# A change to a kernel

A Trainium2 kernel in raw Bass. Each change is traced through the code before it is run; then its result is given, and at the end why.

## The inputs

From the reference program:

~~~python
kernel_name = 'mk_cond_seq_d4_seqx_r4_68aaa9'
~~~

The reference program's inputs, by name, type and shape:

~~~text
x: float32 [16, 256, 256]
cond_256: float32 [16, 64]
fside_BxS_0: float32 [16, 256]
L0_cond_Wd: float32 [128, 256]
L0_cond_bd: float32 [128]
L0_cond_Wu: float32 [256, 128]
L0_cond_bu: float32 [256]
L0_cond_Wdd: float32 [32768, 64]
L0_cond_bdd: float32 [32768]
L0_cond_Wdu: float32 [32768, 64]
L0_cond_bdu: float32 [32768]
L1_cond_weight: float32 [256]
L1_cond_bias: float32 [256]
L1_cond_lin_w: float32 [256, 64]
L1_cond_lin_b: float32 [256]
L2_cond_W_t1: float32 [256, 64]
L2_cond_b_t1: float32 [256]
L2_cond_W_t2: float32 [256, 256]
L2_cond_b_t2: float32 [256]
L2_cond_W_c: float32 [1536, 256]
L2_cond_b_c: float32 [1536]
L2_cond_W_qkv: float32 [768, 256]
L2_cond_b_qkv: float32 [768]
L2_cond_W_o: float32 [256, 256]
L2_cond_b_o: float32 [256]
L2_cond_W_f1: float32 [1024, 256]
L2_cond_b_f1: float32 [1024]
L2_cond_W_f2: float32 [256, 1024]
L2_cond_b_f2: float32 [256]
L3_cond_norm_w: float32 [256, 64]
L3_cond_up_w: float32 [2048, 256]
L3_cond_down_w: float32 [256, 1024]
~~~

## The kernel

This version passes the check below. Parts that the changes do not touch are left out, as marked.

~~~python
from contextlib import ExitStack
import concourse.bass as bass
from concourse import mybir
F32 = mybir.dt.float32
F32R = mybir.dt.float32r
BF16 = mybir.dt.bfloat16
ALU = mybir.AluOpType
ACT = mybir.ActivationFunctionType
AX = mybir.AxisListType
P = 128
NB = 16
L = 256
D = 256
BN = 128
HC = 64
NH = 16
DH = D // NH
FF = 1024
RT = L // P
KT = D // P
FT = FF // P
NCH = 16
CHC = BN * D // NCH
QTS = 4
HALF = 512
DELTA = 0.1
EPS_LN = 1e-5
EPS_RMS = 1e-6
Q_MIN = 1e-5
ROUND = 1.5 * 2.0 ** 23
KQ = 3 * DH
KM = KQ + 2
PE_A = ["down", "up", "ht", "q", "k", "v"]
PE_S = [f"s{u}" for u in range(NH)]
PE_M = [f"m{g}" for g in range(4)]
# ... lines 36 to 46 stand in the diff
DVE_M = [f"{part}{g}" for g in range(4) for part in ("hi", "lo")]
DVE_O = ["rec0", "norm0", "rec1", "norm1"]
DVE_C = ["gate1", "st0", "st1", "ag0", "ag1", "n0", "n1", "gate2"]
DVE_D = ["h0", "h1", "amax0", "step0", "inv0", "back0", "ra0", "rb0",
         "h2", "h3", "amax1", "step1", "inv1", "back1", "ra1", "rb1", "y0", "y1"]
POOL_A = ["xbu", "ve0", "rs0", "w2", "x1", "xr", "ve1", "rs1", "lo"]
POOL_C = ["x2", "xr", "ve", "rs", "lo", "x3"]
POOL_D = ["ve", "rs", "lo"]
def at(steps, name, b):
    return b * len(steps) + (steps.index(name) + 1)
# ... lines 57 to 71 stand in the diff
    "POOL": """
        A.down A.up C.proj C.ln A.lna C.ht A.ln A.ht C.g3 C.xt""".split(),
  },
  "one": {
    "SP": """
        B.m0 A.load B.m1 B.m2 B.m3 A.k""".split(),
    "PE": """
        A.down A.up B.s0 B.s1 B.s2 B.s3 B.m0 B.s4 B.s5 B.s6 B.s7 A.ht B.m1 B.t0 B.s8 B.t1 B.s9 A.q B.t2 B.s10 B.o0 B.t3
        B.s11 B.o1 A.k B.t4 B.m2 B.t5 B.o2 B.s12 B.o3 A.v B.t6 B.o4 B.s13 B.t7 B.o5 B.s14 B.o6 B.o7 B.s15 B.t8 B.m3 B.t9
        B.t10 B.o8 B.t11 B.o9 B.t12 B.o10 B.t13 B.t14 B.o11 B.t15 B.o12 B.o13 B.o14 B.o15""".split(),
    "ACT": """
        A.down A.ht B.t0 B.t1 A.q B.t2 B.t3 B.t4 A.k B.t5 A.v B.t6 B.t7 B.t8 B.t9 B.t10 B.t11 B.t12 B.t13 B.t14 B.t15""".split(),
    "DVE": """
        A.up B.s0 B.s1 A.lna B.s2 B.s3 B.m0 A.ln B.s4 B.s5 A.lnb B.s6 B.s7 B.m1 B.s8 B.s9 B.s10 B.s11 B.m2 A.q B.s12 A.k
        B.s13 B.s14 A.cur B.s15 B.o7 B.m3 B.o15""".split(),
    "POOL": """
        A.down A.up A.lna A.ln A.ht""".split(),
  },
  "two": {
    "SP": """
        C.ot B.m0 A.load B.m1 B.m2 B.m3 A.k""".split(),
    "PE": """
        A.down C.ot A.up C.proj B.s0 B.s1 B.s2 B.s3 B.m0 C.ht B.s4 B.s5 C.f0 B.s6 B.s7 C.f1 C.f2 A.ht B.m1 B.s8 C.f3 B.t0
        B.s9 A.q B.t1 B.t2 B.s10 B.o0 B.t3 B.s11 A.k B.m2 B.t4 B.o1 B.o2 B.o3 B.t5 B.s12 A.v B.t6 B.s13 B.o4 C.g0 B.o5 B.t7
        B.o6 B.s14 B.o7 B.t8 B.s15 C.g1 B.t9 B.m3 B.t10 B.o8 B.o9 C.g2 B.t11 B.t12 B.o10 B.o11 B.t13 C.g3 B.o12 B.o13 B.t14
        B.t15 C.xt B.o14 B.o15""".split(),
    "ACT": """
        A.down C.ot C.ht C.f0 C.f1 A.ht C.f2 C.f3 B.t0 B.t1 B.t2 B.t3 A.q B.t4 A.k B.t5 B.t6 A.v B.t7 B.t8 B.t9 B.t10 B.t11
        B.t12 B.t13 B.t14 B.t15 C.xt""".split(),
    "DVE": """
        A.up C.proj B.s0 B.s1 B.s2 C.ln A.lna B.s3 C.lnb B.m0 A.ln B.s4 B.s5 A.lnb B.s6 B.s7 B.m1 B.s8 B.s9 B.s10 B.s11 B.m2
        A.q A.k B.s12 B.s13 B.s14 A.cur B.o7 B.s15 B.m3 C.g3 B.o15""".split(),
    "POOL": """
        A.down A.up C.proj C.ln A.lna A.ln C.ht A.ht C.g3 C.xt""".split(),
# ... lines 106 to 120 stand in the diff
    "POOL": """
        C.proj C.ln C.ht C.g3 C.xt""".split(),
  },
}
OWN_ORDER = {1: "one", 2: "two", NB: "drain"}
def order(slices, a, b, c, d):
    on = {"A": a, "B": b, "C": c, "D": d}
    out = []
    for name in slices:
        what = name[2:].rstrip("0123456789")
        if on[name[0]]:
            out.append((name[0], what, int(name[2 + len(what):] or 0)))
    return out
def cond_seq_kernel(nc, xT, x, hyper, base, cols, k64, rows, w_qkv, w_o, w_f1, w_f2, w_up, w_down, out,
                    rows_scratch, cur_scratch, qk_scratch):
    ctx = ExitStack()
    with ctx:
        def sb(name, shape, dt):
            return ctx.enter_context(nc.sbuf_tensor(name, shape, dt))
        def sem(name):
            return ctx.enter_context(nc.semaphore(name))
        wqkv_hi = sb("wqkv_hi", [P, KT, 3 * D], F32R)
        wqkv_lo_at = nc.sbuf_base
        wqkv_lo = sb("wqkv_lo", [P, KT, 3 * D], F32R)
        wf1_hi = sb("wf1_hi", [P, KT, FF], F32R)
        wf1_lo_at = nc.sbuf_base
        wf1_lo = sb("wf1_lo", [P, KT, FF], F32R)
# ... lines 148 to 151 left out
        wf2 = sb("wf2", [P, FT, D], F32)
        wq3 = sb("wq3", [P, FT, D], BF16)
# ... lines 154 to 157 left out
        identb = sb("identb", [P, P], BF16)
# ... lines 159 to 187 left out
        mvA = sb("mvA", [P, RT, 2], F32)
        rsA = sb("rsA", [P, 2, RT], F32)
        nmax = sb("nmax", [P, 2, 8], F32)
        m_hi = sb("m_hi", [8, 2, P], F32R)
        m_lo = sb("m_lo", [8, 2, P], F32R)
        Pr = sb("Pr", [P, 3, 2 * L], F32)
        rec = sb("rec", [P, RT, 8], F32)
        o_t = sb("o_t", [P, RT, D], F32)
        oT = sb("oT", [P, KT, L], F32)
        xc = sb("xc", [P, RT, D], F32)
        xcr = sb("xcr", [P, RT, D], F32)
        stC = sb("stC", [P, RT, 6], F32)
        mvC = sb("mvC", [P, RT, 2], F32)
        rsC = sb("rsC", [P, 2, RT], F32)
        hC = sb("hC", [P, KT, L], F32)
        hC_hi = sb("hC_hi", [P, KT, L], F32R)
        hC_lo = sb("hC_lo", [P, KT, L], F32R)
        G = sb("G", [P, FT, L], F32)
        x3 = sb("x3", [P, 2, RT, D], F32)
        hD = sb("hD", [P, KT, L], F32)
        hD_hi = sb("hD_hi", [P, KT, L], F32R)
        hD_lo = sb("hD_lo", [P, KT, L], F32R)
        sq = sb("sq", [P, D], F32)
        gl_at = nc.sbuf_base
        gl = sb("gl", [P, 2, HALF], F32)
        hd = sb("hd", [P, FF], F32)
        ssD = sb("ssD", [P, RT], F32)
# ... lines 215 to 221 stand in the diff
            t = nc.alloc_sbuf_tensor_at(name, shape, dt, offset=stage_at)
            stage_at += 4 * words
            return t
        hyp = staged("hyp", [P, 4, CHC], F32, 4 * CHC)
        gen = staged("gen", [2 * NB, 4, CHC], F32, 4 * CHC)
        wc = staged("wc", [P, KT, 6 * D], F32, KT * 6 * D)
        base_t = staged("base_t", [P, 2, 2, D], F32, 4 * D)
        condbd = staged("condbd", [P, 2 * NB], F32, 2 * NB)
        c64 = staged("c64", [HC, NB + 3 * D], F32, NB + 3 * D)
        wt2 = staged("wt2", [P, KT, D], F32, KT * D)
        side = staged("side", [P, KT, NB], F32, KT * NB)
        zb = staged("zb", [P, 4, KT, NB], F32, 4 * KT * NB)
        s1 = staged("s1", [P, KT, NB], F32, KT * NB)
        s2 = staged("s2", [P, KT, NB], F32, KT * NB)
        assert stage_at <= nc.sbuf_base, (stage_at, nc.sbuf_base)
        row_t = nc.alloc_sbuf_tensor_at("row_t", [NB, 8 * D], F32, offset=wup_lo_at)
        tb = nc.alloc_sbuf_tensor_at("tb", [NB, 8, D], F32, offset=wup_lo_at + 32 * D)
        wqkv_raw = nc.alloc_sbuf_tensor_at("wqkv_raw", [P, KT * 3 * D], F32, offset=wqkv_lo_at)
        wf1_raw = nc.alloc_sbuf_tensor_at("wf1_raw", [P, KT * FF], F32, offset=wf1_lo_at)
        wup_raw = nc.alloc_sbuf_tensor_at("wup_raw", [P, KT * 2 * FF], F32, offset=wup_lo_at)
        wdn_raw = nc.alloc_sbuf_tensor_at("wdn_raw", [P, FT * D], F32, offset=gl_at)
        bank = [ctx.enter_context(nc.psum_tensor(f"bank{i}", [P, HALF], F32)) for i in range(8)]
        F_BANK = [bank[5], bank[1], bank[2], bank[5]]
        S_BANK = [bank[3 * (u % 2)] if u < 8 else bank[0] for u in range(NH)]
        pe_a, pe_s, pe_m, pe_t, pe_o, pe_c, pe_d = (sem(f"pe_{s}") for s in "asmtocd")
        act_a, act_t, act_c, act_d = (sem(f"act_{s}") for s in "atcd")
        dve_a, dve_s, dve_m, dve_o, dve_c, dve_d = (sem(f"dve_{s}") for s in "asmocd")
        pool_a, pool_c, pool_d = (sem(f"pool_{s}") for s in "acd")
        xT_in, x_in, cur_in, tA_in, tC_in = (sem(f"{s}_in") for s in ("xT", "x", "cur", "tA", "tC"))
        qh_out, ql_out, kh_out, kl_out = (sem(f"{s}_out") for s in ("qh", "ql", "kh", "kl"))
# ... lines 252 to 257 stand in the diff
        small_in, k64_in, side_in, row_in, wt2_in, wc_in, cond_in, base_in = (
            sem(f"{s}_in") for s in ("small", "k64", "side", "row", "wt2", "wc", "cond", "base"))
        wqkv_in, wo_in, wf1_in, wup_in, wf2_in, wdn_in = (sem(f"{s}_in") for s in ("wqkv", "wo", "wf1", "wup", "wf2", "wdn"))
        act_w, dve_w, pe_w, prep, zero = sem("act_w"), sem("dve_w"), sem("pe_w"), sem("prep"), sem("zero")
        cur_ready = sem("cur_ready")
        pre_pe, pre_act, ones_set = sem("pre_pe"), sem("pre_act"), sem("ones_set")
        rows_out, cond_clear = sem("rows_out"), sem("cond_clear")
        block = ctx.enter_context(nc.Block())
        PREP = ["z1", "d1", "r1", "s1", "z2a", "z2", "d2", "r2", "s2", "mod", "scale3", "tbl", "a12", "co",
                "tb1", "tb2", "c", "a1co", "a2bf", "w2", "identb"]
        PRE_PE = ["t1", "t2", "mod", "s3", "tb", "a12", "co"]
        ACT_W = ["qkv", "f1", "up"]
        DVE_W = ["base", "qkv", "f1", "up", "wabs", "mean", "inv", "wround", "wclip", "wq"]
        def turns(eng, body, engine, before={}):
            full = ORDERS["full"][engine]
            def alone(t):
                slices = order(ORDERS[OWN_ORDER.get(t, "full")][engine], t < NB, 1 <= t <= NB, 2 <= t <= NB + 1, t >= 3)
                if (t, None) in before:
                    before[t, None]()
                first = 0
                for k, one in enumerate(slices):
                    if (t, one) in before:
                        body(t, t % 2, slices[first:k])
                        before[t, one]()
                        first = k
                body(t, t % 2, slices[first:])
            for t in range(4):
                alone(t)
# ... lines 286 to 290 left out
        def past(eng, sem_, steps, name, b, back):
            if not isinstance(b, int) or b >= back:
                eng.wait_ge(sem_, at(steps, name, b - back))
        @block.sync
        def _(sp):
# ... lines 296 to 322 left out
                    generated(i, s)
            sp.dma_start(base_t[:, :, :, :].rearrange("p a b c -> p (a b c)"), base).then_inc(base_in, 16)
            sp.wait_ge(prep, PREP.index("a2bf") + 1)
            sp.dma_start(rows_scratch, tb[:, 0:5, :]).then_inc(rows_out, 16)
            def load_rows(b):
                sp.dma_start(xT_t[:, :, :], xT[bass.ds(b, 1)].rearrange("o p a b -> (o p) a b")).then_inc(xT_in, 16)
                sp.dma_start(x_t[:, :, :], x[bass.ds(b, 1)].rearrange("o p a b -> (o p) a b")).then_inc(x_in, 16)
            def load_weights(b):
                sp.dma_start(cur[:, :].rearrange("p (s n) -> p s n", s=2),
                             cur_scratch[:, bass.ds(b, 1)].rearrange("s o p n -> (o p) s n")).then_inc(cur_in, 16)
                sp.dma_start(tA[:, :, :].rearrange("p a b -> p (a b)"),
                             rows_scratch[bass.ds(b, 1), 0:2, :].rearrange("o a b -> o (a b)").to_broadcast([P, 2 * D])).then_inc(tA_in, 16)
            load_rows(0)
            for s in range(4):
                generated(NCH // 4 - 1, s)
            sp.wait_ge(rows_out, 16)
            for s in range(4):
                sp.wait_ge(gen_out[s], 16 * (NCH // 4))
            load_weights(0)
            sp.dma_start(wqkv_raw[:, :], w_qkv).then_inc(wqkv_in, 16)
            sp.wait_ge(prep, len(PREP))
            sp.dma_start(wf1_raw[:, :], w_f1).then_inc(wf1_in, 16)
            sp.dma_start(wup_raw[:, :], w_up).then_inc(wup_in, 16)
            def late_weights():
                sp.dma_start(wf2[:, :, :].rearrange("p k n -> p (k n)"), w_f2).then_inc(wf2_in, 16)
                sp.dma_start(wdn_raw[:, :], w_down).then_inc(wdn_in, 16)
            def turn(t, par, slices):
                a, b, c = t, t - 1, t - 2
# ... lines 351 to 356 stand in the diff
                        for parts, ready_hi, ready_lo, outs, w in (
                                ((q_hi, q_lo), "qhi1", "qlo1", (qh_out, ql_out), 0),
                                ((k_hi, k_lo), "khi1", "klo1", (kh_out, kl_out), 2)):
                            sp.wait_ge(act_a, at(ACT_A, ready_hi, a))
                            sp.dma_start(qk_scratch[w], parts[0][:, :, :].rearrange("p a b -> p (a b)").bitcast(F32)).then_inc(outs[0], 16)
                            sp.wait_ge(dve_a, at(DVE_A, ready_lo, a))
                            sp.dma_start(qk_scratch[w + 1], parts[1][:, :, :].rearrange("p a b -> p (a b)").bitcast(F32)).then_inc(outs[1], 16)
                        for outs, dst, srcs, arrived in (((qh_out, ql_out), Qp, (0, 0, 1), qp_in), ((kh_out, kl_out), Kp, (2, 3, 2), kp_in)):
                            sp.wait_ge(outs[0], 16 * a + 16)
                            sp.wait_ge(outs[1], 16 * a + 16)
                            if not isinstance(a, int) or a >= 2:
                                sp.wait_ge(pe_t, at(PE_T, "t15", a - 2))
                            for half in range(2):
                                for r, w in enumerate(srcs):
                                    sp.dma_start(
                                        dst[64 * half + DH * r:64 * half + DH * (r + 1), par, :, :].rearrange("d (j c) n -> d j (c n)", j=4).bitcast(F32),
                                        qk_scratch[w, 64 * half:64 * half + 64, :].rearrange("(j d) n -> d j n", j=4)).then_inc(arrived, 16)
                    elif (stage, what) == ("B", "m"):
                        sp.wait_ge(dve_m, at(DVE_M, f"lo{n}", b))
                        for half in range(2):
                            for row, part in ((KQ, m_hi), (KQ + 1, m_lo)):
                                src = part[4 * half:4 * half + 4, n % 2, :]
                                sp.dma_start(Qp[64 * half + row:64 * half + row + 1, 1 - par, 2 * n:2 * n + 2, :].bitcast(F32),
                                             src.bitcast(F32)).then_inc(mx_in[n], 16)
                    elif (stage, what) == ("A", "load"):
                        if not isinstance(t, int) or t + 1 < NB:
                            sp.wait_ge(pe_a, xT_used)
                            sp.wait_ge(pool_a, x_read)
                            sp.wait_ge(dve_a, x_used)
                            load_weights(upcoming)
                            load_rows(upcoming)
                    elif (stage, what) == ("C", "ot"):
                        past(sp, dve_c, DVE_C, "gate2", c, 1)
# ... lines 390 to 395 stand in the diff
            turns(sp, turn, "SP", {(1, None): late_weights})
            for r in range(RT):
                sp.wait_ge(y_out[r], 16 * NB)
        @block.tensor
        def _(pe):
            def three(dst, lhs, rhs, first, last):
                for i, (l, r) in enumerate(((lhs[0], rhs[0]), (lhs[1], rhs[0]), (lhs[0], rhs[1]))):
                    mm = pe.matmul(dst, l, r, start=first and i == 0, stop=last and i == 2)
                return mm
            def generate(i, s):
                pe.wait_ge(hyp_in[s], i * 16 + 16)
                for q in range(QTS):
                    if not isinstance(i, int) or i or s:
                        pe.wait_ge(gen_act if q % 2 == 0 else gen_dve, i * 8 + (2 * s + q // 2 - 1))
                    pe.matmul(bank[q][0:2 * NB, :], condbd[:, :], hyp[:, s, q * HALF:(q + 1) * HALF], start=True, stop=True).then_inc(hyp_mm, 1)
            pe.wait_ge(k64_in, 16)
            for m in range(KT):
                mm = pe.matmul(bank[4][:, m * NB:(m + 1) * NB], c64[:, NB + m * P:NB + (m + 1) * P], c64[:, 0:NB], start=True, stop=True)
            mm.then_inc(pre_pe, 1)
            pe.wait_ge(cond_in, 32)
            generate(0, 0)
            pe.wait_ge(wt2_in, 16)
            pe.wait_ge(prep, PREP.index("s1") + 1)
            for m in range(KT):
                for k in range(KT):
                    mm = pe.matmul(bank[5][:, m * NB:(m + 1) * NB], wt2[:, k, m * P:(m + 1) * P], s1[:, k, :], start=k == 0, stop=k == KT - 1)
            mm.then_inc(pre_pe, 1)
            generate(0, 1)
            pe.wait_ge(wc_in, 16)
            pe.wait_ge(prep, PREP.index("s2") + 1)
# ... lines 426 to 439 left out
            pe.wait_ge(prep, PREP.index("mod") + 1)
# ... lines 441 to 447 left out
            pe.wait_ge(prep, len(PREP))
            def with_qkv():
                pe.wait_ge(dve_w, at(DVE_W, "qkv", 0))
            def with_f1():
                pe.wait_ge(dve_w, at(DVE_W, "f1", 0))
# ... lines 453 to 458 left out
            def turn(t, par, slices):
                a, b, c, d = t, t - 1, t - 2, t - 3
                with_c = any(s[0] == "C" for s in slices)
# ... lines 462 to 550 left out
                def c_ot():
                    pe.wait_ge(dve_o, at(DVE_O, "norm1", c))
                    past(pe, dve_c, DVE_C, "gate2", c, 1)
                    if isinstance(c, int) and c == 0:
# ... lines 555 to 559 left out
                def c_proj():
                    pe.wait_ge(act_c, at(ACT_C, "ot", c))
# ... lines 562 to 571 left out
                def c_f(n):
                    if n == 0:
                        pe.wait_ge(pool_c, at(POOL_C, "lo", c))
                    if n == 3:
                        pe.wait_ge(act_c, at(ACT_C, "gelu1", c))
# ... lines 577 to 579 left out
                                       (hC_hi[:, k, :], hC_lo[:, k, :]), k == 0, k == KT - 1)
                    mm.then_inc(pe_c, 1)
                def c_g(n):
                    r = n // 2
                    if n == 0:
                        pe.wait_ge(act_c, at(ACT_C, "gelu7", c))
                        if not isinstance(a, int) or a < NB:
                            pe.wait_ge(dve_a, at(DVE_A, "klo1", a))
                    for k in range(4 * (n % 2), 4 * (n % 2) + 4):
                        mm = pe.matmul(bank[5][:, r * D:(r + 1) * D], G[:, k, r * P:(r + 1) * P], wf2[:, k, :], start=k == 0, stop=k == FT - 1)
                    if n == 3:
                        mm.then_inc(pe_c, 1)
                def c_xt():
                    pe.wait_ge(pool_c, at(POOL_C, "x3", c))
                    past(pe, dve_d, DVE_D, "y1", c, 1)
                    for k in range(KT):
                        for r in range(RT):
                            mm = pe.transpose(bank[6][:, k * L + r * P:k * L + (r + 1) * P], x3[:, par, r, k * P:(k + 1) * P], ident)
                    mm.then_inc(pe_d, 1)
                def d_u(n):
                    r, col = n // 2, (n % 2) * HALF
                    if n == 0:
                        pe.wait_ge(pool_d, at(POOL_D, "lo", d))
                    else:
                        pe.wait_ge(act_d, at(ACT_D, f"gelu{n - 1}", d))
                    lhs = [(hD_hi[:, k, r * P:(r + 1) * P], hD_lo[:, k, r * P:(r + 1) * P]) for k in range(KT)]
                    for k in range(KT):
                        c0 = FF + col
# ... lines 608 to 632 stand in the diff
                        {"down": a_down, "up": a_up, "ht": a_ht, "q": a_q, "k": a_k, "v": a_v}[what]()
                    elif stage == "B":
                        {"s": b_s, "m": b_m, "t": b_t, "o": b_o}[what](n)
                    elif stage == "C" and what in ("ot", "proj", "ht", "xt"):
# ... lines 637 to 644 stand in the diff
            def generated(i, s):
                if not isinstance(i, int):
                    act.wait_ge(gen_out[s], i * 16)
                for q in (0, 2):
                    act.wait_ge(hyp_mm, i * (4 * QTS) + (QTS * s + q + 1))
                    act.activation(gen[:, s, q * HALF:(q + 1) * HALF], bank[q][0:2 * NB, :], ACT.Copy).then_inc(gen_act, 1)
            act.wait_ge(prep, PREP.index("z1") + 1)
            act.activation(zb[:, 1], zb[:, 0], ACT.Exp, scale=-1.0).then_inc(pre_act, 1)
            generated(0, 0)
            act.wait_ge(prep, PREP.index("z2") + 1)
            act.activation(zb[:, 3], zb[:, 2], ACT.Exp, scale=-1.0).then_inc(pre_act, 1)
            generated(0, 1)
            generated(0, 2)
            act.wait_ge(prep, PREP.index("tbl") + 1)
            act.activation(tb[:, 6, :], tb[:, 5, :], ACT.Tanh).then_inc(pre_act, 1)
            generated(0, 3)
            def high_part(hi, raw, arrived):
                act.wait_ge(arrived, 16)
                act.activation(hi[:, :, :].rearrange("p k n -> p (k n)"), raw[:, :], ACT.Copy).then_inc(act_w, 1)
            with act.Fori(1, NCH // 4) as i:
                for s in range(4):
                    generated(i, s)
            act.wait_ge(rows_out, 16)
            act.wait_ge(prep, len(PREP))
            for s in range(4):
                act.wait_ge(gen_out[s], 16 * (NCH // 4))
            def qkv_weights():
# ... lines 672 to 675 left out
            def turn(t, par, slices):
# ... lines 677 to 685 left out
                def a_ht():
                    act.wait_ge(pe_a, at(PE_A, "ht", a))
                    past(act, pool_a, POOL_A, "lo", a, 1)
                    modulate(hA, bank[4], 0, a, act_a)
                    act.wait_ge(act_a, at(ACT_A, "ev1", a))
                    past(act, pe_a, PE_A, "v", a, 1)
                    act.activation(hA_hi[:, :, :], hA[:, :, :], ACT.Copy).then_inc(act_a, 1)
                def a_parts(what, src, dst, bias, outs):
                    act.wait_ge(pe_a, at(PE_A, what, a))
                    if not isinstance(a, int) or a >= 1:
# ... lines 696 to 698 left out
                def a_v():
                    act.wait_ge(pe_a, at(PE_A, "v", a))
                    past(act, pe_o, PE_O, "o15", a, 2)
                    act.activation(Va[:, par, :, :, 0:DH], bank[4][:, :].rearrange("p (r h e) -> p r h e", r=RT, h=NH),
                                   ACT.Copy).then_inc(act_a, 1)
                def b_t(h):
# ... lines 705 to 707 left out
                    else:
                        past(act, pe_o, PE_O, "o15", b, 1)
                    act.activation(Pr[:, h % 3, :], bank[1 + h % 2][:, :], ACT.Exp, scale=DH ** -0.5).then_inc(act_t, 1)
                def c_ot():
                    act.wait_ge(pe_c, at(PE_C, "ot", c))
                    past(act, pe_c, PE_C, "proj", c, 1)
                    act.activation(oT[:, :, :].rearrange("p k n -> p (k n)"), bank[5][:, :], ACT.Copy).then_inc(act_c, 1)
                def c_ht():
                    act.wait_ge(pe_c, at(PE_C, "ht", c))
                    past(act, pool_c, POOL_C, "lo", c, 1)
                    modulate(hC, bank[5], 4, c, act_c)
                    act.wait_ge(act_c, at(ACT_C, "ev1", c))
                    past(act, pe_c, PE_C, "f3", c, 1)
                    act.activation(hC_hi[:, :, :], hC[:, :, :], ACT.Copy).then_inc(act_c, 1)
                def c_f(n):
                    act.wait_ge(pe_c, at(PE_C, f"f{n}", c))
                    past(act, pe_c, PE_C, "y", c, 1)
                    for m in (2 * n, 2 * n + 1):
                        act.activation(G[:, m, :], F_BANK[n][:, (m % 2) * L:(m % 2 + 1) * L], ACT.Gelu_apprx_tanh,
                                       bias=bf1[:, m:m + 1]).then_inc(act_c, 1)
                def c_xt():
                    act.wait_ge(pool_c, at(POOL_C, "x3", c))
                    for r in range(RT):
                        if r:
                            act.wait_ge(act_d, at(ACT_D, "sq0", c))
                        else:
                            past(act, pool_d, POOL_D, "ve", c, 1)
                            past(act, act_d, ACT_D, "sq1", c, 1)
                        act.activation(sq[:, :], x3[:, par, r, :], ACT.Square, scale=D ** -0.5, accum_out=ssD[:, r:r + 1]).then_inc(act_d, 1)
                    act.wait_ge(pe_d, at(PE_D, "xt", c))
                    past(act, pool_d, POOL_D, "lo", c, 1)
                    for k in range(KT):
                        act.activation(hD[:, k, :], bank[6][:, k * L:(k + 1) * L], ACT.Copy, scale=scale3[:, k, bass.ds(c, 1)]).then_inc(act_d, 1)
                    act.wait_ge(act_d, at(ACT_D, "ev1", c))
                    past(act, pe_d, PE_D, "v3", c, 1)
                    act.activation(hD_hi[:, :, :], hD[:, :, :], ACT.Copy).then_inc(act_d, 1)
                def d_u(n):
                    act.wait_ge(pe_d, at(PE_D, f"g{n}", d))
                    if n == 0:
                        act.wait_ge(pool_d, at(POOL_D, "rs", d))
                    if n >= 2:
                        act.wait_ge(dve_d, at(DVE_D, f"h{n - 2}", d))
# ... lines 750 to 762 stand in the diff
                            a_down()
                        elif what == "ht":
                            a_ht()
                        elif what == "q":
                            a_parts("q", bank[4], q_hi, bq, qh_out)
                        elif what == "k":
                            a_parts("k", bank[5], k_hi, bk, kh_out)
                        elif what == "v":
                            a_v()
                    elif stage == "B" and what == "t":
                        b_t(n)
                    elif stage == "C":
                        if what == "ot":
                            c_ot()
                        elif what == "ht":
                            c_ht()
                        elif what == "f":
                            c_f(n)
                        elif what == "xt":
                            c_xt()
# ... lines 783 to 790 stand in the diff
            def bcast(col, n):
                return col.unsqueeze(2).to_broadcast([P, col.shape[1], n])
            def z(i):
                return zb[:, i]
            done = [0]
            def step(ins):
                ins.then_inc(prep, 1)
                done[0] += 1
            def after_last():
                dve.wait_ge(prep, done[0])
            def generated(i, s):
                if not isinstance(i, int):
                    dve.wait_ge(gen_out[s], i * 16)
                for q in (1, 3):
                    dve.wait_ge(hyp_mm, i * (4 * QTS) + (QTS * s + q + 1))
                    dve.tensor_copy(gen[:, s, q * HALF:(q + 1) * HALF], bank[q][0:2 * NB, :]).then_inc(gen_dve, 1)
            mm4 = bank[4][:, 0:KT * NB].rearrange("p (k n) -> p k n", k=KT)
            mm5 = bank[5][:, 0:KT * NB].rearrange("p (k n) -> p k n", k=KT)
            dve.wait_ge(small_in, 16)
            dve.wait_ge(pre_pe, 1)
            step(dve.tensor_tensor(z(0), mm4, bcast(bt1, NB), ALU.add))
            dve.wait_ge(pre_act, 1)
            step(dve.tensor_scalar(z(1), z(1), 1.0, None, ALU.add))
            after_last()
            step(dve.reciprocal(z(1), z(1)))
            after_last()
            step(dve.tensor_tensor(s1[:, :, :], z(0), z(1), ALU.mult))
            generated(0, 0)
# ... lines 819 to 853 left out
            step(dve.tensor_copy(identb[:, :], ident))
            assert done[0] == len(PREP)
# ... lines 856 to 858 left out
            def low_part(hi, lo, raw, step_):
                dve.wait_ge(act_w, at(ACT_W, step_, 0))
                dve.tensor_tensor(lo[:, :, :].rearrange("p k n -> p (k n)"), raw[:, :],
                                  hi[:, :, :].rearrange("p k n -> p (k n)").bitcast(F32), ALU.subtract).then_inc(dve_w, 1)
# ... lines 863 to 865 left out
            dve.wait_ge(prep, len(PREP))
# ... lines 867 to 877 left out
            def late_weights():
                low_part(wf1_hi, wf1_lo, wf1_raw, "f1")
# ... lines 880 to 882 left out
            def ternary():
# ... lines 884 to 892 left out
                dve.tensor_scalar(wq3[:, :, :].rearrange("p k n -> p (k n)"), dwn, -1.0, None, ALU.max).then_inc(dve_w, 1)
            def turn(t, par, slices):
                a, b, c, d = t, t - 1, t - 2, t - 3
                def stats(src, st, mv, sem_, steps, names, batch):
                    values = [at(steps, names[r], batch) for r in range(RT)]
                    values = [v if isinstance(v, int) else dve.to_reg(v) for v in values]
                    for r in range(RT):
                        dve.bn_stats(st[:, r, :], src[:, r, :]).then_inc(sem_, 1)
                    for r in range(RT):
                        dve.wait_ge(prep, len(PREP))
# ... lines 903 to 908 left out
                def a_up():
                    dve.wait_ge(pe_a, at(PE_A, "up", a))
                    dve.wait_ge(pool_a, at(POOL_A, "xbu", a))
                    past(dve, pe_a, PE_A, "ht", a, 1)
# ... lines 913 to 926 left out
                def a_parts(what, src, hi, lo, bias, outs):
                    dve.wait_ge(act_a, at(ACT_A, f"{what}hi1", a))
                    if not isinstance(a, int) or a >= 1:
                        dve.wait_ge(outs, 16 * a)
                    for m in range(2):
                        dve.scalar_tensor_tensor(lo[:, m, :], src[:, m * L:(m + 1) * L], bias[:, m:m + 1], hi[:, m, :].bitcast(F32),
# ... lines 933 to 943 left out
                def b_m(g):
# ... lines 945 to 947 left out
                    elif not isinstance(b, int) or b >= 1:
                        dve.wait_ge(mx_in[g + 2], 64 * b)
                    dve.tensor_copy(m_hi[:, g % 2, :], bank[0][0:8, 0:P]).then_inc(dve_m, 1)
                    dve.wait_ge(dve_m, at(DVE_M, f"hi{g}", b))
                    dve.tensor_tensor(m_lo[:, g % 2, :], bank[0][0:8, 0:P], m_hi[:, g % 2, :].bitcast(F32), ALU.subtract).then_inc(dve_m, 1)
                def b_o(h):
# ... lines 954 to 959 left out
                    else:
                        past(dve, dve_o, DVE_O, "norm1", b, 1)
                        past(dve, pe_c, PE_C, "ot", b, 1)
# ... lines 963 to 970 left out
                def c_proj():
                    dve.wait_ge(pe_c, at(PE_C, "proj", c))
                    dve.wait_ge(tC_in, 16 * c + 16)
                    past(dve, pe_c, PE_C, "ht", c, 1)
# ... lines 975 to 982 left out
                    dve.wait_ge(pool_c, at(POOL_C, "xr", c))
                    normalise(xc, mvC, rsC, dve_c)
                def c_g(n):
                    if n != 3:
                        return
                    dve.wait_ge(pe_c, at(PE_C, "y", c))
                    past(dve, dve_d, DVE_D, "y1", c, 2)
                    dve.tensor_tensor(x3[:, par, :, :], bank[5][:, :].rearrange("p (r n) -> p r n", r=RT), over_rows(tC[:, 1, :]),
                                      ALU.mult).then_inc(dve_c, 1)
                def d_u(n):
                    dve.wait_ge(pe_d, at(PE_D, f"v{n}", d))
                    dve.wait_ge(act_d, at(ACT_D, f"gelu{n}", d))
                    if n == 2:
                        dve.wait_ge(dve_d, at(DVE_D, "rb0", d))
                    elif n == 0:
                        past(dve, dve_d, DVE_D, "rb1", d, 1)
                    dve.scalar_tensor_tensor(hd[:, (n % 2) * HALF:(n % 2 + 1) * HALF], bank[7][:, :], rsD[:, 1, n // 2:n // 2 + 1],
                                             gl[:, n % 2, :], ALU.mult, ALU.mult).then_inc(dve_d, 1)
                def d_quant(r):
                    top, size, inv, back = (am[:, r, i:i + 1] for i in range(4))
                    dve.wait_ge(dve_d, at(DVE_D, f"h{2 * r + 1}", d))
                    dve.tensor_reduce(top, hd[:, :], AX.X, ALU.max, apply_absolute_value=True).then_inc(dve_d, 1)
                    dve.wait_ge(dve_d, at(DVE_D, f"amax{r}", d))
                    dve.tensor_scalar(size, top, Q_MIN, 1.0 / 127.0, ALU.max, ALU.mult).then_inc(dve_d, 1)
                    dve.wait_ge(dve_d, at(DVE_D, f"step{r}", d))
                    dve.reciprocal(inv, size).then_inc(dve_d, 1)
                    dve.tensor_tensor(back, size, wmean[:, 0:1], ALU.mult).then_inc(dve_d, 1)
# ... lines 1010 to 1016 stand in the diff
                    dve.wait_ge(dve_d, at(DVE_D, f"back{r}", d))
                    if not isinstance(d, int) or d >= 1:
                        dve.wait_ge(y_out[r], 16 * d)
                    dve.scalar_tensor_tensor(ys[:, r, :], bank[6][:, 0:D], am[:, r, 3:4], x3[:, 1 - par, r, :], ALU.mult, ALU.add).then_inc(dve_d, 1)
                for stage, what, n in slices:
                    if stage == "A":
                        if what == "up":
                            a_up()
                        elif what == "lna":
                            a_n0()
                        elif what == "ln":
                            a_ln()
                        elif what == "lnb":
                            a_n1()
                        elif what == "cur":
                            if not isinstance(t, int) or t + 1 < NB:
                                combine(t + 1)
                        elif what == "q":
                            a_parts("q", bank[4], q_hi, q_lo, bq, ql_out)
                        elif what == "k":
                            a_parts("k", bank[5], k_hi, k_lo, bk, kl_out)
                    elif stage == "B":
                        if what == "s":
                            b_s(n)
                        elif what == "m":
                            b_m(n)
                        elif what == "o":
                            b_o(n)
                    elif stage == "C":
# ... lines 1046 to 1053 left out
                    else:
                        if what == "u":
                            d_u(n)
                        elif what == "quant":
                            d_quant(n)
                        elif what == "y":
                            d_y(n)
            turns(dve, turn, "DVE", {(0, ("A", "ln", 0)): qkv_weights, (1, ("B", "o", 15)): late_weights, (2, ("B", "o", 15)): ternary})
        @block.gpsimd
        def _(pool):
# ... lines 1064 to 1073 left out
            pool.wait_ge(prep, len(PREP))
# ... lines 1075 to 1078 left out
            def turn(t, par, slices):
# ... lines 1080 to 1105 left out
                def low_part(lo, full, hi, sem_):
                    pool.tensor_tensor(lo[:, :, :], full[:, :, :], hi[:, :, :].bitcast(F32), ALU.subtract).then_inc(sem_, 1)
                def a_ht():
                    pool.wait_ge(act_a, at(ACT_A, "hi", a))
                    past(pool, pe_a, PE_A, "v", a, 1)
                    low_part(hA_lo, hA, hA_hi, pool_a)
                def c_ht():
                    pool.wait_ge(act_c, at(ACT_C, "hi", c))
                    past(pool, pe_c, PE_C, "f3", c, 1)
# ... lines 1115 to 1130 left out
                def c_xt():
                    pool.wait_ge(act_d, at(ACT_D, "sq1", c))
                    past(pool, act_d, ACT_D, "gelu3", c, 1)
                    past(pool, dve_d, DVE_D, "h3", c, 1)
                    rstd(ssD[:, :], rsD, eps_rms, pool_d, POOL_D, "ve", c)
                    pool.wait_ge(act_d, at(ACT_D, "hi", c))
                    past(pool, pe_d, PE_D, "v3", c, 1)
                    low_part(hD_lo, hD, hD_hi, pool_d)
                for stage, what, n in slices:
                    if stage == "A":
# ... lines 1141 to 1148 left out
                        elif what == "ht":
                            a_ht()
                    elif stage == "C":
# ... lines 1152 to 1155 left out
                        elif what == "ht":
# ... lines 1157 to 1159 left out
                        elif what == "xt":
# ... lines 1161 to 1214 left out
~~~

## The check

Each version is built for the chip and then run in the instruction-level simulator with its race detector on. The run must end, and the outputs must be finite and agree with the reference within bounds. A version can fail by a data race, a semaphore race, a deadlock, NaN or inf, wrong values, a read of memory that it has not written, or a refusal by the build. The simulator fills memory that was never written with NaN and refuses most reads of bytes that still belong to an earlier tile.

## Change 1, to the kernel above

~~~diff
--- before.py
+++ after.py
@@ -36,11 +36,11 @@
 PE_T = [f"t{h}" for h in range(NH)]
 PE_O = [f"o{h}" for h in range(NH)]
 PE_C = ["ot", "proj", "ht", "f0", "f1", "f2", "f3", "y"]
-PE_D = ["xt", "g0", "v0", "g1", "v1", "g2", "v2", "g3", "v3", "qt0", "y0", "qt1", "y1"]
+PE_D = ["xt", "g0", "v0", "g1", "v1", "g2", "v2", "g3", "v3", "y0", "y1"]
 ACT_A = ["relu", "ev0", "ev1", "hi", "qhi0", "qhi1", "khi0", "khi1", "v"]
 ACT_T = [f"exp{h}" for h in range(NH)]
 ACT_C = ["ot", "ev0", "ev1", "hi"] + [f"gelu{m}" for m in range(FT)]
-ACT_D = ["sq0", "sq1", "ev0", "ev1", "hi", "gelu0", "gelu1", "gelu2", "gelu3", "qt0", "qt1"]
+ACT_D = ["sq0", "sq1", "ev0", "ev1", "hi", "gelu0", "gelu1", "gelu2", "gelu3"]
 DVE_A = ["x0", "st0", "st1", "ag0", "ag1", "n0", "n1", "st2", "st3", "ag2", "ag3", "n2", "n3",
          "qlo0", "qlo1", "klo0", "klo1"]
 DVE_S = [f"max{u}" for u in range(NH)]
@@ -57,15 +57,15 @@
 ORDERS = {
   "full": {
     "SP": """
-        C.ot B.m0 A.load B.m1 B.m2 B.m3 A.k D.y0 D.y1""".split(),
+        C.ot B.m0 A.load D.qt0 B.m1 B.m2 B.m3 A.k D.qt1 D.y0 D.y1""".split(),
     "PE": """
         A.down B.s0 C.ot B.s1 A.up C.proj D.u0 B.s2 B.s3 D.u1 B.m0 C.ht B.s4 B.s5 D.u2 B.s6 B.s7 C.f0 C.f1 C.f2 A.ht B.m1
         C.f3 B.t0 B.s8 B.t1 D.u3 B.s9 A.q B.s10 B.o0 B.t2 B.s11 B.t3 B.o1 A.k B.t4 B.o2 B.m2 B.t5 B.o3 B.t6 B.s12 A.v B.o4
-        B.o5 B.s13 B.t7 C.g0 B.s14 B.o6 B.t8 B.s15 B.t9 B.o7 B.m3 C.g1 D.qt0 B.t10 C.g2 B.o8 D.y0 D.qt1 B.o9 B.o10 B.t11
-        B.t12 C.g3 B.t13 B.t14 B.o11 B.t15 B.o12 D.y1 B.o13 C.xt B.o14 B.o15""".split(),
+        B.o5 B.s13 B.t7 C.g0 B.s14 B.o6 B.t8 B.s15 B.t9 B.o7 B.m3 C.g1 B.t10 C.g2 B.o8 D.y0 B.o9 B.o10 B.t11 B.t12 C.g3
+        B.t13 B.t14 B.o11 B.t15 B.o12 D.y1 B.o13 C.xt B.o14 B.o15""".split(),
     "ACT": """
         A.down C.ot D.u0 D.u1 C.ht D.u2 C.f0 C.f1 C.f2 A.ht B.t0 B.t1 C.f3 B.t2 B.t3 A.q B.t4 A.k B.t5 B.t6 D.u3 B.t7 B.t8
-        B.t9 B.t10 D.qt0 B.t11 B.t12 A.v B.t13 D.qt1 B.t14 B.t15 C.xt""".split(),
+        B.t9 B.t10 B.t11 B.t12 A.v B.t13 B.t14 B.t15 C.xt""".split(),
     "DVE": """
         B.s0 A.up C.proj B.s1 A.lna C.ln D.u0 B.s2 B.s3 C.lnb B.m0 D.u1 A.ln B.s4 B.s5 D.quant0 B.s6 A.lnb B.s7 B.m1 D.u2
         B.s8 B.s9 B.s10 B.s11 A.q B.m2 A.k B.s12 D.u3 B.s13 B.s14 B.s15 B.o7 B.m3 D.quant1 D.y0 C.g3 D.y1 A.cur B.o15""".split(),
@@ -106,15 +106,15 @@
   },
   "drain": {
     "SP": """
-        C.ot B.m0 B.m1 B.m2 B.m3 D.y0 D.y1""".split(),
+        C.ot B.m0 D.qt0 B.m1 B.m2 B.m3 D.qt1 D.y0 D.y1""".split(),
     "PE": """
         C.ot B.s0 C.proj B.s1 B.s2 D.u0 B.s3 D.u1 B.m0 B.s4 C.ht B.s5 D.u2 B.s6 B.s7 C.f0 C.f1 C.f2 C.f3 B.m1 B.t0 B.s8 D.u3
         B.s9 B.t1 B.o0 B.t2 B.s10 B.t3 B.o1 B.s11 B.m2 B.o2 B.t4 B.o3 B.t5 B.t6 B.s12 B.o4 B.s13 B.o5 B.t7 C.g0 B.s14 B.o6
-        B.o7 B.s15 D.qt0 C.g1 B.t8 B.t9 B.m3 B.o8 B.t10 C.g2 D.y0 B.o9 B.t11 D.qt1 B.t12 B.o10 B.t13 B.o11 C.g3 B.o12 B.t14
-        B.t15 B.o13 D.y1 B.o14 B.o15 C.xt""".split(),
+        B.o7 B.s15 C.g1 B.t8 B.t9 B.m3 B.o8 B.t10 C.g2 D.y0 B.o9 B.t11 B.t12 B.o10 B.t13 B.o11 C.g3 B.o12 B.t14 B.t15 B.o13
+        D.y1 B.o14 B.o15 C.xt""".split(),
     "ACT": """
-        C.ot D.u0 D.u1 C.ht D.u2 C.f0 C.f1 C.f2 C.f3 B.t0 B.t1 B.t2 B.t3 B.t4 B.t5 D.u3 B.t6 B.t7 D.qt0 B.t8 B.t9 B.t10
-        B.t11 D.qt1 B.t12 B.t13 B.t14 B.t15 C.xt""".split(),
+        C.ot D.u0 D.u1 C.ht D.u2 C.f0 C.f1 C.f2 C.f3 B.t0 B.t1 B.t2 B.t3 B.t4 B.t5 D.u3 B.t6 B.t7 B.t8 B.t9 B.t10 B.t11
+        B.t12 B.t13 B.t14 B.t15 C.xt""".split(),
     "DVE": """
         B.s0 C.proj B.s1 C.ln D.u0 C.lnb B.s2 B.s3 B.m0 B.s4 D.u1 B.s5 B.s6 D.quant0 B.s7 B.m1 D.u2 B.s8 B.s9 B.s10 B.s11
         B.m2 B.s12 B.s13 B.s14 D.u3 B.s15 B.o7 B.m3 D.quant1 D.y0 C.g3 D.y1 B.o15""".split(),
@@ -215,7 +215,7 @@
         rsD = sb("rsD", [P, 2, RT], F32)
         am = sb("am", [P, RT, 4], F32)
         qi = sb("qi", [P, RT, FF], BF16)
-        qT = sb("qT", [P, FT, P], BF16)
+        qT = sb("qT", [P, RT, FT, P], BF16)
         ys = sb("ys", [P, RT, D], F32)
         def staged(name, shape, dt, words):
             nonlocal stage_at
@@ -252,6 +252,7 @@
         qp_in, kp_in = sem("qp_in"), sem("kp_in")
         mx_in = [sem(f"mx_in{g}") for g in range(4)]
         y_out = [sem(f"y_out{r}") for r in range(RT)]
+        qt_in = [sem(f"qt_in{r}") for r in range(RT)]
         hyp_in = [sem(f"hyp_in{i}") for i in range(4)]
         gen_out = [sem(f"gen_out{i}") for i in range(4)]
         hyp_mm, gen_act, gen_dve = sem("hyp_mm"), sem("gen_act"), sem("gen_dve")
@@ -351,6 +352,8 @@
                 index = lambda v: v if isinstance(v, int) else sp.snap(v)
                 upcoming, gated, stored = index(t + 1), index(t - 2), index(t - 3)
                 value = lambda v: v if isinstance(v, int) else sp.to_reg(v)
+                rounded = [value(at(DVE_D, f"rb{r}", t - 3)) for r in range(RT)]
+                multiplied = [value(at(PE_D, f"y{r}", t - 4)) if not isinstance(t, int) or t >= 4 else None for r in range(RT)]
                 xT_used, x_read, x_used = value(at(PE_A, "up", a)), value(at(POOL_A, "xr", a)), value(at(DVE_A, "x0", a))
                 for stage, what, n in slices:
                     if (stage, what) == ("A", "k"):
@@ -390,6 +393,12 @@
                         past(sp, pool_c, POOL_C, "xr", c, 1)
                         sp.dma_start(tC[:, :, :].rearrange("p a b -> p (a b)"),
                                      rows_scratch[bass.ds(gated, 1), 2:5, :].rearrange("o a b -> o (a b)").to_broadcast([P, 3 * D])).then_inc(tC_in, 16)
+                    elif (stage, what) == ("D", "qt"):
+                        sp.wait_ge(prep, len(PREP))
+                        sp.wait_ge(dve_d, rounded[n])
+                        if multiplied[n] is not None:
+                            sp.wait_ge(pe_d, multiplied[n])
+                        sp.dma_start_transpose(qT[:, n, :, :], qi[:, n, :]).then_inc(qt_in[n], 16)
                     elif (stage, what) == ("D", "y"):
                         sp.wait_ge(dve_d, at(DVE_D, f"y{n}", t - 3))
                         sp.dma_start(out[bass.ds(stored, 1), n * P:(n + 1) * P, :].rearrange("o p n -> (o p) n"), ys[:, n, :]).then_inc(y_out[n], 16)
@@ -608,25 +617,20 @@
                         mm = three(bank[6][:, :], lhs[k], (wup_hi[:, k, c0:c0 + HALF], wup_lo[:, k, c0:c0 + HALF]), k == 0, k == KT - 1)
                     mm.then_inc(pe_d, 1)
                     if n == 0:
-                        past(pe, act_d, ACT_D, "qt1", d, 1)
+                        past(pe, dve_d, DVE_D, "h3", d, 1)
                     else:
                         pe.wait_ge(dve_d, at(DVE_D, f"h{n - 1}", d))
                     for k in range(KT):
                         mm = three(bank[7][:, :], lhs[k], (wup_hi[:, k, col:col + HALF], wup_lo[:, k, col:col + HALF]), k == 0, k == KT - 1)
                     mm.then_inc(pe_d, 1)
-                def d_qt(r):
-                    pe.wait_ge(dve_d, at(DVE_D, "h3" if r == 0 else "rb1", d))
-                    if r == 1:
-                        pe.wait_ge(act_d, at(ACT_D, "qt0", d))
-                    for k in range(FT):
-                        mm = pe.transpose(bank[7][:, :].bitcast(BF16)[:, k * P:(k + 1) * P], qi[:, r, k * P:(k + 1) * P], identb[:, :])
-                    mm.then_inc(pe_d, 1)
                 def d_y(r):
-                    pe.wait_ge(act_d, at(ACT_D, f"qt{r}", d))
+                    pe.wait_ge(qt_in[r], 16 * d + 16)
+                    if r == 0:
+                        pe.wait_ge(act_d, at(ACT_D, "gelu3", d))
                     if r == 1:
                         pe.wait_ge(dve_d, at(DVE_D, "y0", d))
                     for k in range(FT):
-                        mm = pe.matmul(bank[6][:, 0:D], qT[:, k, :], wq3[:, k, :], start=k == 0, stop=k == FT - 1)
+                        mm = pe.matmul(bank[6][:, 0:D], qT[:, r, k, :], wq3[:, k, :], start=k == 0, stop=k == FT - 1)
                     mm.then_inc(pe_d, 1)
                 for stage, what, n in slices:
                     if stage == "A" and what in ("down", "up", "ht", "q", "k", "v"):
@@ -637,8 +641,8 @@
                         {"ot": c_ot, "proj": c_proj, "ht": c_ht, "xt": c_xt}[what]()
                     elif stage == "C" and what in ("f", "g"):
                         {"f": c_f, "g": c_g}[what](n)
-                    elif stage == "D" and what in ("u", "qt", "y"):
-                        {"u": d_u, "qt": d_qt, "y": d_y}[what](n)
+                    elif stage == "D" and what in ("u", "y"):
+                        {"u": d_u, "y": d_y}[what](n)
             turns(pe, turn, "PE", {(0, ("A", "q", 0)): with_qkv, (2, None): with_f1, (3, None): with_up})
         @block.scalar
         def _(act):
@@ -750,13 +754,6 @@
                     else:
                         past(act, dve_d, DVE_D, f"h{n + 2}", d, 1)
                     act.activation(gl[:, n % 2, :], bank[6][:, :], ACT.Gelu, scale=rsD[:, 1, n // 2:n // 2 + 1]).then_inc(act_d, 1)
-                def d_qt(r):
-                    act.wait_ge(pe_d, at(PE_D, f"qt{r}", d))
-                    if r:
-                        act.wait_ge(pe_d, at(PE_D, "y0", d))
-                    else:
-                        past(act, pe_d, PE_D, "y1", d, 1)
-                    act.activation(qT[:, :, :].rearrange("p k n -> p (k n)"), bank[7][:, :].bitcast(BF16), ACT.Copy).then_inc(act_d, 1)
                 for stage, what, n in slices:
                     if stage == "A":
                         if what == "down":
@@ -783,8 +780,6 @@
                     elif stage == "D":
                         if what == "u":
                             d_u(n)
-                        elif what == "qt":
-                            d_qt(n)
             turns(act, turn, "ACT", {(0, ("A", "ht", 0)): qkv_weights, (1, None): late_weights})
         @block.vector
         def _(dve):
@@ -1010,7 +1005,8 @@
                     dve.wait_ge(dve_d, at(DVE_D, f"inv{r}", d))
                     dve.tensor_scalar(hd[:, :], hd[:, :], inv, ROUND, ALU.mult, ALU.add).then_inc(dve_d, 1)
                     dve.wait_ge(dve_d, at(DVE_D, f"ra{r}", d))
-                    past(dve, pe_d, PE_D, f"qt{r}", d, 1)
+                    if not isinstance(d, int) or d >= 1:
+                        dve.wait_ge(qt_in[r], 16 * d)
                     dve.tensor_scalar(qi[:, r, :], hd[:, :], -ROUND, 127.0, ALU.add, ALU.min).then_inc(dve_d, 1)
                 def d_y(r):
                     dve.wait_ge(pe_d, at(PE_D, f"y{r}", d))
~~~

### Trace

1. Hunks, in order.
 - Step lists: `PE_D` goes from 13 to 11 names and `ACT_D` from 11 to 9; every `qt` name goes.
 - `ORDERS` "full" and "drain": `D.qt0` and `D.qt1` leave PE and ACT and enter SP.
 - `qT` becomes `[P, RT, FT, P]` BF16, 2048 to 4096 bytes per partition.
 - Two new semaphores, `qt_in[r]`.
 - SP `turn`: values `rounded` and `multiplied`, and a `("D", "qt")` branch issuing `dma_start_transpose(qT[:, n, :, :], qi[:, n, :])`.
 - PE: `d_u(0)` guards bank 7 by `h3`; `d_qt` goes; `d_y` waits on `qt_in[r]` and, for r = 0, on `gelu3`; it reads `qT[:, r, k, :]`.
 - PE and ACT dispatch lose `qt`; ACT `d_qt` goes.
 - DVE `d_quant`: the guard before writing `qi[:, r, :]` becomes `qt_in[r]` at `16 * d`.

2. Step counts. `at` uses `len(steps)` and `index`, so totals follow the lists. Do the increments follow too? PE per D batch: `xt` (1), four `d_u` with two each (8), two `d_y` (2), giving 11. ACT: sq0, sq1, ev0, ev1, hi, then gelu0..3, giving 9. Program order agrees: `C.xt` is last in a turn or follows all D slices, and the next turn runs u0..u3, y0, y1 of that batch. For batch 0, `y0` is 10 and `y1` 11; for batch 1, `y0` is 21. The counts close.

3. Parsing of slices. `D.qt0` gives `what = "qt"`, n = 0, matched by SP's branch. "one" and "two" contain no D, as d is on only for `t >= 3`. Turns 17 and 18 use "full" filtered, so SP runs `D.qt0 D.qt1 D.y0 D.y1` there too (turn 17 adds `C.ot`). No turn with D lacks its transposes.

4. Values at the trips. At t = 3, `rounded[0]` is `rb0` of batch 0, index 7 in `DVE_D`, value 8; `multiplied` is None because `t >= 4` is false. At t = 4, `rounded[0]` is 18 + 8 = 26 and `multiplied[0]` is `y0` of batch 0, 10. At t = 18, d = 15: `rounded[0]` = 278, `multiplied[1]` = `y1` of batch 14 = 165. For t below 3 the integers are meaningless but no D slice uses them. In the dynamic loop, `value(...)` makes registers by `to_reg`, the form already used for `xT_used`. These are four more held values per turn; the printed lines give no register limit.

5. Does the transpose read `qi` after its write? DVE's `tensor_scalar(qi[:, r, :], ...)` increments to `rb{r}`, and SP does `sp.wait_ge(dve_d, rounded[n])` before issuing. `DVE_D` order is h0 h1 amax0 .. rb0 h2 h3 .. rb1 y0 y1, and the slice order u0 u1 quant0 u2 u3 quant1 y0 y1 agrees, so the value cannot be met early. `sp.wait_ge(prep, len(PREP))` is already satisfied and harmless.

6. Is `qi[:, r]` overwritten while an earlier transpose reads it? For d = 1 DVE waits `qt_in[r] >= 16`, the full increment of batch 0's transpose; for d = 15 it waits 240. The Trainium skill's DMA page says that only the full 16 means all the data landed, and that is what is waited for. Closed.

7. Is `qT[:, r]` overwritten while PE still reads it? SP waits `pe_d` at `y{r}` of batch t - 4, the previous batch, whose increment sits on the last matmul of that row block. Different r use disjoint 2048-byte halves, so qt1 may land while y0 reads. The new read waits `qt_in[r] >= 16 * d + 16`, 16 for batch 0 and 256 for batch 15. Can two transposes in flight feed one semaphore? The next on `qt_in[r]` follows `rb{r}`, itself after `qt_in[r] >= 16 * d`, so only one is ever in flight per semaphore.

8. PSUM bank 6. `d_y(0)` starts into `bank[6][:, 0:D]`, last read by ACT's gelu3. The old path got that order through ACT `qt0`; the new line waits `gelu3` of d explicitly. `d_y(1)` waits DVE `y0`. `c_xt` writes bank 6 under `past(pe, dve_d, DVE_D, "y1", c, 1)`. Next batch's `d_u(0)` waits POOL `lo`, which follows ACT `hi`, after `ev1` read the bank. Closed.

9. PSUM bank 7. With the transposes gone, the printed D accesses are PE's `d_u` second half and DVE's `scalar_tensor_tensor`. For n = 0, `h3` of d - 1 covers the last DVE read; for n = 1..3, `h{n-1}`. Lines 462 to 550 are left out and could name banks, but nothing printed puts another user on bank 7.

10. Other waits lost with ACT `d_qt` and PE `d_qt`. `hd` is protected by `rb0`/`rb1` in DVE `d_u`; `gl` by `h{n+2}`; `rsD` by POOL's gelu3 and h3 waits; `x3` by `y1` two batches back. None named qt. `wq3` is written by `ternary` on DVE in turn 2; PE's first `y0` in turn 3 follows `qt_in[0]`, which follows SP's wait on `rb0` of DVE, later than `ternary` on that queue. Closed.

11. Deadlock in "full". SP's `D.qt0` blocks B.m1. `rb0` needs DVE up to `D.quant0`, before `B.s6` and `B.m1`; that needs PE `D.u1`, before `B.m0` on PE. SP's own `B.m0` and `A.load` come before it and need `lo0`, `up`, `xr`, `x0`, all earlier pieces. `quant0` waits only the previous turn's transpose. `D.qt1` follows `B.m3` and `A.k`; `rb1` follows DVE `B.m3` and precedes DVE `D.y0`. PE `D.y0` needs only qt0 and gelu3; PE `D.y1` needs qt1 and DVE `y0`. SP `D.y0` after qt1 waits a later DVE step. No cycle.

12. Deadlock in "drain". SP: `B.m0 D.qt0 B.m1`. DVE: `B.m0 B.s4 D.u1 B.s5 B.s6 D.quant0 B.s7 B.m1`. PE places `D.u1` before `B.m0`. The end matches "full". Turn 18: quant0, qt0, quant1, qt1, PE y0, DVE y0, PE y1. No cycle.

13. Is the transpose legal? It is BF16, 2 bytes; SBUF to SBUF; 128 partitions, a multiple of 16; row starts are 2048-byte steps. The Trainium skill's DMA page requires HWDGE issue and an SBUF destination, and SP satisfies the first. It also warns of two transposing streams; only SP transposes in the printed lines, and both go on its queue. No remote writes appear. The required layout is `qT[p, r, k, j] = qi[j, r, 128k + p]`, the ordinary block transpose of [128, 1024] into [128, 8, 128]; the Trainium skill does not state how the 3-D destination is filled, so this stays the main uncertainty.

14. Memory. Growth is 2048 bytes per partition; the total cannot be formed with buffers left out. `gl` and `hd` still adjoin under `wdn_raw` (4096 + 4096 = 8192 bytes), and `qT` lies after both.

15. Weighing. No fault was found. The riskiest new access is the DMA write of `qT[:, n]` against PE's previous reads, closed by `sp.wait_ge(pe_d, multiplied[n])`; its data reach PE through `pe.wait_ge(qt_in[r], 16 * d + 16)`. The remaining doubts are the 3-D destination's element order and the space and register totals, none of which shows a failure. The forecast is a pass.

Verdict before the run: it passes the check (chance of passing: 77 in 100).

### Result

The version passed the check. It also gave the right result on a Trainium2 chip.

## Why change 1 passed

A near version failed with a data race:

~~~text
PsumBankConflict: PSUM bank conflict (core 0): PE WRITE(bank6) and the earlier Activation READ(bank6) both use PSUM bank 6, partitions 0-31, and nothing orders them: the earlier instruction is Activation instruction #765 and engine PE is only synchronized with Activation instructions through #764.
Prior Instruction I-5986 : ACT Activation wait:S[dve_d]>=254 out=[dt.float32@gl_set+512:[[1024, 128], [1, 512]]] in=[dt.float32@bank6_set:[[512, 128], [1, 512]], 0, dt.float32@rsD_set+3:[[4, 128], [1, 1]], 0] func=ActivationFunctionType.Gelu  update:S[act_d]++1
[cut]
~~~

From that version to this one:

~~~diff
--- before.py
+++ after.py
@@ -353,4 +353,6 @@
                 upcoming, gated, stored = index(t + 1), index(t - 2), index(t - 3)
                 value = lambda v: v if isinstance(v, int) else sp.to_reg(v)
+                rounded = [value(at(DVE_D, f"rb{r}", t - 3)) for r in range(RT)]
+                multiplied = [value(at(PE_D, f"y{r}", t - 4)) if not isinstance(t, int) or t >= 4 else None for r in range(RT)]
                 xT_used, x_read, x_used = value(at(PE_A, "up", a)), value(at(POOL_A, "xr", a)), value(at(DVE_A, "x0", a))
                 for stage, what, n in slices:
@@ -393,6 +395,8 @@
                                      rows_scratch[bass.ds(gated, 1), 2:5, :].rearrange("o a b -> o (a b)").to_broadcast([P, 3 * D])).then_inc(tC_in, 16)
                     elif (stage, what) == ("D", "qt"):
-                        sp.wait_ge(dve_d, at(DVE_D, f"rb{n}", t - 3))
-                        past(sp, pe_d, PE_D, f"y{n}", t - 3, 1)
+                        sp.wait_ge(prep, len(PREP))
+                        sp.wait_ge(dve_d, rounded[n])
+                        if multiplied[n] is not None:
+                            sp.wait_ge(pe_d, multiplied[n])
                         sp.dma_start_transpose(qT[:, n, :, :], qi[:, n, :]).then_inc(qt_in[n], 16)
                     elif (stage, what) == ("D", "y"):
@@ -622,4 +626,6 @@
                 def d_y(r):
                     pe.wait_ge(qt_in[r], 16 * d + 16)
+                    if r == 0:
+                        pe.wait_ge(act_d, at(ACT_D, "gelu3", d))
                     if r == 1:
                         pe.wait_ge(dve_d, at(DVE_D, "y0", d))
~~~

The easiest break is PSUM bank 6. ACT's last Gelu of a batch, gelu3, reads `bank[6][:, :]`, and `D.y0` then writes `bank[6][:, 0:D]` from PE. The passing kernel ordered them through ACT's `qt0` copy, issued after gelu3, on which `d_y` waited. That copy is gone. The new `qt_in[0]` wait reaches back only to rb0, hence to h0, h1 and gelu1.

The line that keeps it right is `pe.wait_ge(act_d, at(ACT_D, "gelu3", d))` under `if r == 0:`.

The near version lacks it. Its message names an Activation read of `bank6` with output `gl_set+512` and `rsD_set+3` as scale, so n = 3. `S[dve_d]>=254` is 18·14 + 2, h1 of batch 14. The read is therefore gelu3 of batch 14, in turn 17. The PE write is likely `D.y0`; its instruction is cut. PE knew Activation only through #764, likely the Gelu that `C.g0` waits on as gelu7, just before gelu3 (#765).

The rule comes from the message: both use bank 6 and "nothing orders them". The PSUM page agrees that two engines in one bank and quadrant collide. For y1, `pe.wait_ge(dve_d, at(DVE_D, "y0", d))` serves. The SP edits also differ between the versions, but the message concerns none of them.

The trace in hindsight. The forecast was right. Step 8 decided it: it saw that the order "through ACT `qt0`" was lost and that the new line "waits `gelu3` of d explicitly". Step 15 ranked the `qT` write as the riskiest access, while the near version broke on bank 6.

Two false steps. Step 10: "`gl` by `h{n+2}`" holds only for n = 0 and 1; for n = 2 and 3 ACT waits `h{n - 2}` of the same batch, and `gl` stays guarded. Step 11: "`quant0` waits only the previous turn's transpose"; `d_quant` also waits on `dve_d` for h1, amax0, step0, inv0 and ra0, all earlier DVE steps, so no cycle follows.

The counts recompute: 11 and 9 steps, and the values 278, 165, 240 and 256. Step 9 rested partly on left-out lines. The pass settles the doubts of steps 4, 13 and 14 on registers, element order and space; the chip's right result supports the element order there.

To carry over. When an engine's copy step is replaced by a DMA, list every order its semaphore carried, including the PSUM bank reads issued before it on that engine, and check that the consumer's new waits still cover each one.
